# A change to a kernel

A Trainium2 kernel in Tile for eight cores. Each change is traced through the code before it is run; then its result is given, and at the end why.

## The inputs

From the reference program:

~~~python
kernel_name = 'mk_vit_tower_d1_tok_img1024_r4_1e751f'
~~~

The reference program's inputs, by name, type and shape, before any split over the cores:

~~~text
x: bfloat16 [2, 1, 1024, 256]
L0_tok_W1: bfloat16 [256, 128]
L0_tok_b1: bfloat16 [128]
L0_tok_W2: bfloat16 [128, 1]
L0_tok_b2: bfloat16 [1]
L0_attn_W_kv: bfloat16 [256, 64]
L0_attn_g_kv: bfloat16 [64]
L0_attn_W_kdec: bfloat16 [64, 256]
L0_attn_W_vdec: bfloat16 [64, 256]
L0_attn_W_q: bfloat16 [256, 128]
L0_attn_W_qdec: bfloat16 [128, 256]
L0_attn_W_krope: bfloat16 [256, 512]
L0_attn_W_qrope: bfloat16 [128, 512]
L0_attn_W_o: bfloat16 [256, 256]
L0_ffn_gate_weight: bfloat16 [8, 256]
L0_ffn_gate_up_proj: bfloat16 [8, 512, 256]
L0_ffn_down_proj: bfloat16 [8, 256, 256]
L0_ffn_similarity_matrix: bfloat16 [8, 8]
~~~

## The kernel

This version passes the check below. Parts that the changes do not touch are left out, as marked.

~~~python
import numpy as np
import concourse.bass as bass
from concourse import mybir
BF = mybir.dt.bfloat16
HF = mybir.dt.float16
F32 = mybir.dt.float32
U32 = mybir.dt.uint32
ALU = mybir.AluOpType
ACT = mybir.ActivationFunctionType
ENG = mybir.EngineType
AX = mybir.AxisListType
GROUPS = [list(range(8))]
def input_shard_spec():
    heads = ("core_b", "hbm")
    every = ("core_a", "core_b", "hbm")
    return {
        "x": ("core_a", None, None, None),
        "L0_attn_W_kdec": (None, heads),
        "L0_attn_W_vdec": (None, heads),
        "L0_attn_W_qdec": (None, heads),
        "L0_attn_W_krope": (None, heads),
        "L0_attn_W_qrope": (None, heads),
# ... lines 23 to 25 left out
def _rope_table():
    inv = 1.0 / 10000.0 ** (np.arange(0, 32, 2, dtype=np.float32) / 32)
    fr = np.outer(np.arange(1024, dtype=np.float32), inv)
    emb = np.concatenate([fr, fr], -1)
    cos = np.tile(np.cos(emb).T, (4, 1))
    sin = np.tile(np.sin(emb).T, (4, 1))
    return np.stack([cos, sin], 1).astype(np.float32)
def _pair_perms():
    p = np.zeros((128, 2, 2, 128), np.float32)
    for h in range(4):
        for d in range(32):
            dst = 64 * (h % 2) + d
            p[32 * h + d, h // 2, 0, dst] = 1.0
            if d < 16:
                p[32 * h + d + 16, h // 2, 1, dst] = -1.0
            else:
                p[32 * h + d - 16, h // 2, 1, dst] = 1.0
    return p.reshape(128, 512)
def drain(*gens):
    for g in gens:
        for _ in g:
            pass
def chain(*gens):
    for g in gens:
        yield from g
class Plan:
    RINGS = {"m": 2, "x": 1, "S": 2, "o": 1, "p": 4}
    LAT = 0.13
    def __init__(self):
        self.t = {}
        self.users = {}
    def add(self, name, eng, deps=(), fn=None, alloc=None, uses=(), at=0.0):
        assert name not in self.t, name
        deps = list(deps) + list(uses)
        self.t[name] = dict(eng=eng, deps=deps, fn=fn, alloc=alloc, uses=uses, at=at)
        if alloc:
            self.users.setdefault(name, []).append(name)
        for u in uses:
            self.users[u].append(name)
    def order(self):
        t = self.t
        succ = {n: [] for n in t}
        for n, v in t.items():
            for d in v["deps"]:
                succ[d].append(n)
        level = {}
        for n in reversed(list(t)):
            level[n] = min(t[n]["eng"].values()) + max([level[m] + self.LAT for m in succ[n]], default=0.0)
        end, free, rings, out = {}, {}, {k: [] for k in self.RINGS}, []
        on = {}
        todo = dict.fromkeys(t)
        def ring_free(k):
            held = rings[k]
            if len(held) < self.RINGS[k]:
                return 0.0
            us = self.users[held[-self.RINGS[k]]]
            return max(end[u] for u in us) + self.LAT if all(u in end for u in us) else None
        while todo:
            cand = []
            for n in todo:
                v = t[n]
                if any(d not in end for d in v["deps"]):
                    continue
                base, bank = v["at"], None
                if v["alloc"]:
                    opts = [(f, k) for k in v["alloc"] if (f := ring_free(k)) is not None]
                    if not opts:
                        continue
                    f, bank = min(opts, key=lambda o: o[0])
                    base = max(base, f)
                best = None
                for e, d in v["eng"].items():
                    st = max([base, free.get(e, 0.0)] + [end[x] + (0.0 if on[x] == e == "P" else self.LAT) for x in v["deps"]])
                    if best is None or st + d < best[0] + best[1]:
                        best = (st, d, e)
                cand.append((best[0], -level[n], n, best, bank))
            assert cand, ("stuck", list(todo)[:20], rings)
            first = min(c[0] for c in cand)
            st, _, n, (_, d, e), bank = min((c for c in cand if c[0] <= first + 0.02), key=lambda c: c[1])
            del todo[n]
            end[n], on[n] = st + d, e
            free[e] = st + d
            if bank:
                rings[bank].append(n)
            out.append((st, n, e, bank))
        self.end = end
        return out
    def emit(self):
        for _, n, e, bank in self.order():
            if self.t[n]["fn"]:
                self.t[n]["fn"](e, bank)
def kernel(tc, ins, outs):
    import ml_dtypes
    nc = tc.nc
    out = outs[0]
    x = ins["x"]
    SC = float(48.0 ** -0.5)
    eye = np.eye(128, dtype=np.float32)
    blk = np.kron(np.eye(2), np.ones((64, 64))).astype(np.float32)
    tri = -1.0e30 * np.tril(np.ones((128, 128), np.float32), -1)
    cb_d = nc.inline_tensor(np.concatenate([eye, blk, tri], 1).astype(ml_dtypes.bfloat16), name="consts_bf")
    ch_d = nc.inline_tensor(np.concatenate([eye, _pair_perms()], 1).astype(np.float16), name="consts_h")
    cs_d = nc.inline_tensor(_rope_table().astype(np.float16), name="rope_cs")
    cf = np.concatenate([eye, np.tile(np.arange(8, dtype=np.float32), (128, 1))], 1)
    cf_d = nc.inline_tensor(cf.astype(np.float32), name="consts_f32")
    bm = np.zeros((2, 128, 2), np.float32)
    bm[0, :, 0] = 1.0
    bm[1, :, 1] = 1.0
    bm_d = nc.inline_tensor(bm, name="batch_mask")
    with (
        tc.sbuf_pool(name="cst", bufs=1) as cst,
        tc.sbuf_pool(name="per", bufs=1) as per,
        tc.sbuf_pool(name="wrk", bufs=2) as wrk,
        tc.sbuf_pool(name="pp", bufs=4) as pp,
        tc.psum_pool(name="ps_s", bufs=2) as ps_s,
        tc.psum_pool(name="ps_o", bufs=1) as ps_o,
        tc.psum_pool(name="ps_m", bufs=2) as ps_m,
        tc.psum_pool(name="ps_x", bufs=1) as ps_x,
    ):
        def mtile(shape, dt=F32):
            return ps_m.tile(shape, dt, name="m", tag="m")
        def xtile(shape, dt=F32):
            return ps_x.tile(shape, dt, name="x", tag="x")
        def stile():
            return ps_s.tile([128, 2, 512], F32, name="s", tag="s")
        nc.scalar.preload_act_table_set("natural_log_exp_and_others")
        xs = [per.tile([128, 4, 256], BF, name=f"xs{c}") for c in range(2)]
        def load_x(c, lo, n, eng):
            r0 = c * 512 + lo * 128
            eng.dma_start(out=xs[c][:, lo:lo + n, :],
                          in_=x[0, 0, r0:r0 + 128 * n, :].rearrange("(t p) d -> p t d", p=128))
        load_x(0, 0, 2, nc.sync)
        cht = cst.tile([128, 640], HF, name="cht")
        nc.scalar.dma_start(out=cht[:], in_=ch_d[:, :])
        cbt = cst.tile([128, 384], BF, name="cbt")
        load_x(0, 2, 2, nc.sync)
        idb, blkones, trim = cbt[:, 0:128], cbt[:, 128:256], cbt[:, 256:384]
        idh = cht[:, 0:128]
        perm = cht[:, 128:640].rearrange("p (a b m) -> p a b m", a=2, b=2)
        w_q = cst.tile([128, 2, 128], BF, name="w_q")
        nc.scalar.dma_start(out=w_q[:], in_=ins["L0_attn_W_q"][:, :].rearrange("(k p) f -> p k f", p=128))
        w_kv = cst.tile([128, 2, 64], BF, name="w_kv")
        nc.sync.dma_start(out=w_kv[:], in_=ins["L0_attn_W_kv"][:, :].rearrange("(k p) f -> p k f", p=128))
        w_kr = cst.tile([128, 2, 128], BF, name="w_kr")
        nc.scalar.dma_start(out=w_kr[:], in_=ins["L0_attn_W_krope"][:, :].rearrange("(k p) f -> p k f", p=128))
        w_qr = cst.tile([128, 128], BF, name="w_qr")
        nc.sync.dma_start(out=w_qr[:], in_=ins["L0_attn_W_qrope"][:, :])
        cs = [cst.tile([128, 2, 512], HF, name=f"cs{c}") for c in range(2)]
        nc.scalar.dma_start(out=cs[0][:], in_=cs_d[:, :, 0:512])
        nc.sync.dma_start(out=cbt[:], in_=cb_d[:, :])
        w_kd0 = cst.tile([64, 64], BF, name="w_kd0")
        nc.gpsimd.dma_start(out=w_kd0[:], in_=ins["L0_attn_W_kdec"][:, :])
        w_qd0 = cst.tile([128, 64], BF, name="w_qd0")
        nc.gpsimd.dma_start(out=w_qd0[:], in_=ins["L0_attn_W_qdec"][:, :])
        gkv0 = cst.tile([128, 1], BF, name="gkv0")
        for hf in range(2):
            nc.gpsimd.dma_start(out=gkv0[64 * hf:64 * hf + 64, :], in_=ins["L0_attn_g_kv"][:].rearrange("(p o) -> p o", o=1))
        w_vd = cst.tile([64, 64], BF, name="w_vd")
        nc.gpsimd.dma_start(out=w_vd[:], in_=ins["L0_attn_W_vdec"][:, :])
        load_x(1, 0, 4, nc.sync)
        nc.sync.dma_start(out=cs[1][:], in_=cs_d[:, :, 512:1024])
        wgu = per.tile([128, 4, 256], BF, name="wgu")
        nc.sync.dma_start(out=wgu[:], in_=ins["L0_ffn_gate_up_proj"][0].rearrange("(t p) h -> p t h", p=128))
        wdn = per.tile([128, 2, 256], BF, name="wdn")
        nc.sync.dma_start(out=wdn[:], in_=ins["L0_ffn_down_proj"][0].rearrange("(t p) f -> p t f", p=128))
        gw = cst.tile([8, 256], BF, name="gw")
        nc.sync.dma_start(out=gw[:], in_=ins["L0_ffn_gate_weight"][:, :])
        pid = nc.sync.partition_id()
        bmask = cst.tile([128, 2], F32, name="bmask")
        nc.sync.dma_start(out=bmask[:], in_=bm_d[bass.ds(pid // 4, 1), :, :].rearrange("o p b -> (o p) b"))
        w_o = cst.tile([128, 2, 256], BF, name="w_o")
        nc.sync.dma_start(out=w_o[:], in_=ins["L0_attn_W_o"][:, :].rearrange("(k p) f -> p k f", p=128))
        xres = []
        for c in range(2):
            t = per.tile([128, 256], BF, name=f"xres{c}")
            nc.sync.dma_start(out=t[:], in_=x[0, 0, bass.ds((pid % 4) * 128 + c * 512, 128), :])
            xres.append(t)
        cft = cst.tile([128, 136], F32, name="cft")
        nc.sync.dma_start(out=cft[:], in_=cf_d[:, :])
        idf, iota8 = cft[:, 0:128], cft[:, 128:136]
        sim0 = cst.tile([8, 8], BF, name="sim0")
        nc.sync.dma_start(out=sim0[:], in_=ins["L0_ffn_similarity_matrix"][:, :])
        w_kd = cst.tile([64, 2, 2, 64], BF, name="w_kd")
        w_qd = cst.tile([128, 2, 2, 64], BF, name="w_qd")
        V = [per.tile([128, 4, 4, 17], HF, name=f"V{c}") for c in range(2)]
        KH = [per.tile([128, 4, 512], HF, name=f"KH{c}") for c in range(2)]
        zb = cst.tile([128, 512], BF, name="zb")
# ... lines 213 to 217 left out
        eps5 = cst.tile([128, 1], F32, name="eps5")
        nc.vector.memset(eps5[:], 1e-5)
        eps6 = cst.tile([128, 1], F32, name="eps6")
        nc.vector.memset(eps6[:], 1e-6)
        ones_f = cst.tile([128, 128], F32, name="ones_f")
        nc.vector.memset(ones_f[:], 1.0)
        e_base = cst.tile([128, 8], F32, name="e_base")
        nc.gpsimd.memset(e_base[:], float(np.e))
        mhalf = cst.tile([128, 2], F32, name="mhalf")
# ... lines 227 to 231 left out
        gkv = cst.tile([128, 1], F32, name="gkv")
# ... lines 233 to 235 left out
        wall = per.tile([128, 8, 1536], BF, name="wall")
        gateT = cst.tile([128, 2, 8], F32, name="gateT")
        gsum = cst.tile([128, 8], F32, name="gsum")
        idm = cst.tile([128, 2, 128], BF, name="idm")
        K1 = cst.tile([8, 8], F32, name="K1")
        K2 = cst.tile([8, 8], F32, name="K2")
        mine = per.tile([128, 1536], BF, name="wmine")
        def plan_experts(pl):
            tps = {}
            def et(n):
                tp = tps[n] = mtile([128, 512], BF)
                for t in range(4):
                    if n < 2:
                        src = wgu[:, t, 128 * n:128 * n + 128]
                    else:
                        src = wdn[:, t % 2, 128 * (t // 2):128 * (t // 2) + 128]
                    nc.tensor.transpose(tp[:, 128 * t:128 * t + 128], src, idb)
            def spread_wall(e, b):
                with tc.collective(replica_groups=GROUPS, shared_outs=[wall[:]], sems=1) as cc:
                    (sem,) = cc.sems
                    inc = cc.remote_dma_broadcast_einops(wall[:], mine[:], remote_sem=sem, repeat="R p f -> S p R f")
                    cc.wait_inc(sem, inc, acquire=[wall[:]])
# ... lines 258 to 262 left out
            def gt():
                tps["g"] = mtile([128, 2, 8], BF)
                for k in range(2):
                    nc.tensor.transpose(tps["g"][:, k, :], gw[:, 128 * k:128 * k + 128], idb[0:8, 0:8])
            def gate_ev():
                nc.vector.tensor_copy(gateT[:], tps["g"][:])
                for b in range(2):
                    nc.gpsimd.tensor_scalar(idm[:, b, :], idb, bmask[:, b:b + 1], None, op0=ALU.mult)
            def gp():
                tps["s"] = mtile([128, 8])
                for k in range(2):
                    nc.tensor.matmul(tps["s"][:], lhsT=ones_f[:], rhs=gateT[:, k, :], start=(k == 0), stop=(k == 1))
# ... lines 275 to 278 left out
        def gate_sum(gp):
            nc.vector.tensor_scalar(gsum[:], gp[:], -1.0, None, op0=ALU.mult)
            simf = cst.tile([8, 8], F32, name="simf")
            nc.gpsimd.tensor_copy(simf[:], sim0[:])
            nc.gpsimd.tensor_scalar(K1[:], simf[:], 0.7, None, op0=ALU.is_ge)
            nc.gpsimd.tensor_tensor(K1[:], K1[:], simf[:], op=ALU.mult)
            noti = cst.tile([8, 8], F32, name="noti")
            nc.gpsimd.tensor_scalar(noti[:], idf[0:8, 0:8], -1.0, 1.0, op0=ALU.mult, op1=ALU.add)
            nc.gpsimd.tensor_tensor(K1[:], K1[:], noti[:], op=ALU.mult)
            nc.gpsimd.tensor_scalar(noti[:], idf[0:8, 0:8], 1.0e30, None, op0=ALU.mult)
            nc.gpsimd.tensor_tensor(K1[:], K1[:], noti[:], op=ALU.add)
            nc.gpsimd.tensor_scalar(K2[:], idf[0:8, 0:8], 0.1, None, op0=ALU.mult)
        QP = [[per.tile([128, 512], HF, name=f"QP{c}{hp}") for hp in range(2)] for c in range(2)]
        def warm(n, cols=512):
            t = ps_o.tile([128, 512], F32, name="o", tag="o")
            for _ in range(n):
                nc.tensor.matmul(t[:, 0:cols], lhsT=zb[:, 0:128], rhs=zb[:, 0:cols], start=True, stop=True)
        class PhaseA:
            def __init__(self, c):
                self.c = c
                self.pr = {}
                for nm, shp, dt in (("st", [128, 4, 6], F32), ("mv", [128, 4, 2], F32), ("lv", [128, 4], F32),
                                    ("rs", [128, 4], F32), ("xn", [128, 4, 256], HF), ("xnT", [128, 2, 512], HF)):
                    setattr(self, nm, wrk.tile(shp, dt, name=nm))
            def stat(self, t):
                nc.vector.bn_stats(self.st[:, t, :], xs[self.c][:, t, :])
                nc.vector.bn_aggr(self.mv[:, t, :], self.st[:, t, :])
            def stats(self, hf):
                for t in (2 * hf, 2 * hf + 1):
                    self.stat(t)
            def rstd(self, hf, n=2):
                ts = slice(2 * hf, 2 * hf + n)
                nc.scalar.activation(self.lv[:, ts], self.mv[:, ts, 1], ACT.Ln, bias=eps5[:])
                nc.scalar.activation(self.rs[:, ts], self.lv[:, ts], ACT.Exp, scale=-0.5)
            def norm(self, hf, eng):
                for tt in (2 * hf, 2 * hf + 1):
                    eng.tensor_scalar(self.xn[:, tt, :], xs[self.c][:, tt, :], self.mv[:, tt, 0:1],
                                            self.rs[:, tt:tt + 1], op0=ALU.subtract, op1=ALU.mult)
            def trans_mm(self, hf):
                self.tp = getattr(self, "tp", {})
                tp = self.tp[hf] = mtile([128, 2, 256], HF)
                for t in range(2):
                    for k in range(2):
                        nc.tensor.transpose(tp[:, k, 128 * t:128 * t + 128],
                                            self.xn[:, 2 * hf + t, 128 * k:128 * k + 128], idh)
            def trans_ev(self, hf, act):
                (nc.scalar.copy if act else nc.vector.tensor_copy)(self.xnT[:, :, 256 * hf:256 * hf + 256], self.tp[hf][:])
            def qc_mm(self, dst):
                self.qcp = dst
                for k in range(2):
                    nc.tensor.matmul(self.qcp, lhsT=w_q[:, k, :], rhs=self.xnT[:, k, :], start=(k == 0), stop=(k == 1))
            def qc_ev(self, act):
                self.qc = wrk.tile([128, 512], HF, name="qc")
                (nc.scalar.copy if act else nc.vector.tensor_copy)(self.qc[:], self.qcp)
            def kv_mm(self):
                self.kvp = xtile([128, 256])
                for hf in range(2):
                    for k in range(2):
                        nc.tensor.matmul(self.kvp[64 * hf:64 * hf + 64, :], lhsT=w_kv[:, k, :],
                                         rhs=self.xnT[:, k, 256 * hf:256 * hf + 256], start=(k == 0), stop=(k == 1))
            def kv_sq(self):
                self.sq = wrk.tile([128, 256], BF, name="sq")
                nc.scalar.activation(self.sq[:], self.kvp[:], ACT.Square)
            def ss_mm(self, dst):
                self.ssp = dst
                nc.tensor.matmul(dst, lhsT=blkones, rhs=self.sq[:], start=True, stop=True)
            def kv_rms(self):
                lkv = wrk.tile([128, 256], F32, name="lkv")
                nc.scalar.activation(lkv[:], self.ssp, ACT.Ln, scale=1.0 / 64, bias=eps6[:])
                self.rkv = wrk.tile([128, 256], F32, name="rkv")
                nc.scalar.activation(self.rkv[:], lkv[:], ACT.Exp, scale=-0.5)
            def kv_norm(self):
                self.kvn = wrk.tile([64, 512], HF, name="kvn")
                for hf in range(2):
                    hs = slice(64 * hf, 64 * hf + 64)
                    nc.vector.scalar_tensor_tensor(self.kvn[:, 256 * hf:256 * hf + 256], self.kvp[hs, :],
                                                   gkv[hs, 0:1], self.rkv[hs, :], op0=ALU.mult, op1=ALU.mult)
            def rope_mm(self, name, a=None):
                a = mtile([128, 512])[:] if a is None else a
                ops = [(w_qr[:], self.qc[:])] if name == "q" else [(w_kr[:, k, :], self.xnT[:, k, :]) for k in range(2)]
                for i, (w, r) in enumerate(ops):
                    nc.tensor.matmul(a, lhsT=w, rhs=r, start=(i == 0), stop=(i == len(ops) - 1))
                setattr(self, "a" + name, a)
            def rope_t(self, name):
                t = wrk.tile([128, 2, 512], HF, name="t" + name)
                nc.vector.tensor_tensor(t[:], getattr(self, "a" + name).unsqueeze(1).broadcast_to([128, 2, 512]),
                                        cs[self.c][:], op=ALU.mult)
                setattr(self, "t" + name, t)
            def perms(self, name, hp, dst=None):
                t = getattr(self, "t" + name)
                pr = self.pr[name, hp] = mtile([128, 512])[:] if dst is None else dst
                for s in range(2):
                    nc.tensor.matmul(pr, lhsT=perm[:, hp, s, :], rhs=t[:, s, :], start=(s == 0), stop=False)
            def content(self, name, hp):
                wc = (w_qd if name == "q" else w_kd)[:, hp].rearrange("p b s -> p (b s)")
                rc = (self.qc if name == "q" else self.kvn)[:]
                nc.tensor.matmul(self.pr[name, hp], lhsT=wc, rhs=rc, start=False, stop=True)
            def pair_mm(self, name, hp, dst=None):
                self.perms(name, hp, dst)
                self.content(name, hp)
            def pair_ev(self, name, hp, act):
                pr = self.pr[name, hp]
                if name == "q":
                    (nc.scalar.copy if act else nc.vector.tensor_copy)(QP[self.c][hp][:], pr)
                else:
                    for hh in range(2):
                        self.k_ev(hp, hh, act)
            def k_ev(self, hp, hh, act):
                hs = slice(64 * hh, 64 * hh + 64)
                (nc.scalar.copy if act else nc.vector.tensor_copy)(KH[self.c][hs, 2 * hp + hh, :],
                                                                   self.pr["k", hp][hs, :])
            def vals_mm(self, vp):
                self.vp = vp
                for t in range(4):
                    nc.tensor.matmul(vp[:, t, :], lhsT=self.kvn[:, 128 * t:128 * t + 128], rhs=w_vd[:], start=True, stop=True)
            def vals_ev(self, act):
                (nc.scalar.copy if act else nc.vector.tensor_copy)(
                    V[self.c][:, :, :, 0:16], self.vp.rearrange("p t (h s) -> p t h s", h=4))
        def bank(k):
            return stile()[:, 0, :] if k == "S" else (xtile if k == "x" else mtile)([128, 512])[:]
        def plan_a(pl, c, X):
# ... lines 400 to 402 left out
            for t in range(4):
                add(n("st") + str(t), {"D": 0.47}, at=arrive[t // 2], fn=lambda e, b, t=t: X.stat(t))
            for hf in range(2):
                h = str(hf)
                add(n("rs") + h, {"A": 0.45}, [n("st") + str(2 * hf), n("st") + str(2 * hf + 1)], lambda e, b, hf=hf: X.rstd(hf))
                add(n("nm") + h, {"D": 0.52}, [n("rs") + h], lambda e, b, hf=hf: X.norm(hf, nc.vector))
                add(n("tr") + h, {"P": 0.26}, [n("nm") + h], lambda e, b, hf=hf: X.trans_mm(hf), alloc="m")
                add(n("xe") + h, {"D": 0.33, "A": 0.48}, fn=lambda e, b, hf=hf: X.trans_ev(hf, e == "A"), uses=[n("tr") + h])
            xe = [n("xe") + "0", n("xe") + "1"]
            any_ = ("m", "S") if c == 0 else ("m",)
            add(n("rk"), {"P": 0.53}, xe, lambda e, b: X.rope_mm("k", bank(b)), alloc=any_)
            add(n("kv"), {"P": 0.40}, xe, lambda e, b: X.kv_mm(), alloc="x")
            add(n("qc"), {"P": 0.53}, xe, lambda e, b: X.qc_mm(bank(b)), alloc=any_)
            add(n("tk"), {"D": 1.14}, fn=lambda e, b: X.rope_t("k"), uses=[n("rk")], at=15.5)
            add(n("qv"), {"A": 0.48, "D": 0.60}, fn=lambda e, b: X.qc_ev(e == "A"), uses=[n("qc")])
            add(n("sq"), {"A": 0.27}, fn=lambda e, b: X.kv_sq(), uses=[n("kv")])
            add(n("ss"), {"P": 0.13}, [n("sq")], lambda e, b: X.ss_mm(bank(b)[:, 0:256]), alloc=any_)
            add(n("rq"), {"P": 0.26}, [n("qv")], lambda e, b: X.rope_mm("q", bank(b)), alloc=any_)
            add(n("rm"), {"A": 0.82}, fn=lambda e, b: X.kv_rms(), uses=[n("ss")])
            add(n("tq"), {"D": 1.14}, fn=lambda e, b: X.rope_t("q"), uses=[n("rq")])
            add(n("kn"), {"D": 0.80}, [n("rm")], lambda e, b: X.kv_norm(), uses=[n("kv")])
            for hp in range(2):
                h = str(hp)
                add(n("pq") + h, {"P": 0.79}, [n("tq")], lambda e, b, hp=hp: X.pair_mm("q", hp, bank(b)), alloc=any_)
                add(n("eq") + h, {"A": 0.48, "D": 0.60}, fn=lambda e, b, hp=hp: X.pair_ev("q", hp, e == "A"), uses=[n("pq") + h])
                add(n("pk") + h, {"P": 0.79}, [n("tk"), n("kn")], lambda e, b, hp=hp: X.pair_mm("k", hp, bank(b)), alloc=any_)
                add(n("ek") + h, {"A": 0.96, "D": 1.20}, fn=lambda e, b, hp=hp: X.pair_ev("k", hp, e == "A"), uses=[n("pk") + h])
            add(n("va"), {"P": 0.20}, [n("kn")], lambda e, b: X.vals_mm(bank(b)[:, 0:256].rearrange("p (t f) -> p t f", t=4)), alloc=any_)
            add(n("ve"), {"A": 0.26, "D": 0.33}, fn=lambda e, b: X.vals_ev(e == "A"), uses=[n("va")])
        oh1 = [per.tile([128, 9], F32, name=f"oh{g}") for g in range(2)]
        rcv = [per.tile([128, 8, 64], HF, name=f"rcv{c}") for c in range(2)]
        class Attn:
            def __init__(self, c):
                self.c = c
                self.nk = 4 * (c + 1)
                self.units = [(i, hp) for b in range(c + 1) for hp in range(2) for i in range(4 * b, 4 * b + 4)]
                self.ss, self.p, self.o = {}, {}, None
            def off(self, u):
                i = self.units[u][0]
                return 128 * (i % 4) if i // 4 == self.c else 0
            def scores(self, u):
                c = self.c
                i, hp = self.units[u]
                ci, ti, off = i // 4, i % 4, self.off(u)
                s = self.ss[u] = stile()
                for hh in range(2):
                    diag = ci == c
                    if diag:
                        nc.tensor.matmul(s[:, hh, off:off + 128], lhsT=idb, rhs=trim, start=True, stop=False,
                                         skip_group_check=True)
                    nc.tensor.matmul(s[:, hh, off:512], lhsT=KH[ci][:, 2 * hp + hh, 128 * ti:128 * ti + 128],
                                     rhs=QP[c][hp][:, off:512], start=not diag, stop=True, skip_group_check=True)
            def exp(self, u):
                off = self.off(u)
                p = self.p[u] = pp.tile([128, 2, 512], BF, name="p", tag="p")
                nc.scalar.activation(p[:, :, off:512], self.ss.pop(u)[:, :, off:512], ACT.Exp, scale=SC)
            def pv(self, u):
                i, hp = self.units[u]
                ci, ti = i // 4, i % 4
                if u == 0:
                    self.o = ps_o.tile([128, 16, 17], F32, name="o", tag="o")
                    attn_o[self.c] = self.o
                p = self.p.pop(u)
                for qt in range(self.off(u) // 128, 4):
                    for hh in range(2):
                        h = 2 * hp + hh
                        nc.tensor.matmul(self.o[:, 4 * qt + h, :], lhsT=p[:, hh, 128 * qt:128 * qt + 128],
                                         rhs=V[ci][:, ti, h, :], start=(u == 0 and qt == 0 and hh == 0),
                                         stop=(i == self.nk - 1), skip_group_check=True)
            def run(self):
                for u in range(len(self.units)):
                    self.scores(u)
                    self.exp(u)
                    self.pv(u)
            def plan(self, pl):
                c = self.c
                n = lambda s, u: f"{s}{c}_{u}"
                for u, (i, hp) in enumerate(self.units):
                    ci = i // 4
                    w = 512 - self.off(u)
                    deps = [f"eq{c}{hp}", f"ek{ci}{hp}"]
                    pl.add(n("sc", u), {"P": 0.00052 * (2 * w + (256 if ci == c else 0))}, deps,
                           lambda e, b, u=u: self.scores(u), alloc="S")
                    prev = [n("ex", u - 1)] if u else ([f"ex0_7"] if c else [])
                    pl.add(n("ex", u), {"A": 0.07 + 0.00081 * 2 * w}, prev, lambda e, b, u=u: self.exp(u), alloc="p",
                           uses=[n("sc", u)])
                    more = dict(alloc="o") if u == 0 else dict()
                    pl.add(n("pv", u), {"P": 0.025 * 2 * (w // 128)}, [f"ve{ci}"], lambda e, b, u=u: self.pv(u),
                           uses=[n("ex", u)] + ([n("pv", 0)] if u else []), **more)
        attn_o, attn_den = {}, {}
        def health(c):
            ok = wrk.tile([128, 16], F32, name="ok")
            nc.vector.tensor_scalar(ok[:], attn_den[c], 1e-18, None, op0=ALU.is_ge)
            nc.vector.scalar_tensor_tensor(ok[:], attn_den[c], 1e18, ok[:], op0=ALU.is_le, op1=ALU.mult)
            nc.vector.reduce_sum(oh1[c][:, 8:9], ok[:], axis=AX.X)
        snd = [per.tile([128, 8, 64], HF, name=f"snd{c}") for c in range(2)]
        def reciprocals(c):
            rcp = per.tile([128, 16], F32, name=f"rcp{c}")
            nc.vector.reciprocal(rcp[:], attn_o[c][:, :, 16])
            attn_den[c] = rcp[:]
        def send_o(c):
            for b in range(2):
                nc.vector.tensor_tensor(
                    snd[c][:, 4 * b:4 * b + 4, :].rearrange("p t (h d) -> p (t h) d", h=4), attn_o[c][:, :, 0:16],
                    attn_den[c].unsqueeze(2).broadcast_to([128, 16, 16]), op=ALU.mult)
        def exchange_o(c):
            with tc.collective(replica_groups=GROUPS, shared_outs=[rcv[c][:]], sems=1) as cc:
                (sem,) = cc.sems
                inc = cc.remote_dma_broadcast_einops(rcv[c][:], snd[c][:], remote_sem=sem, rearrange="R p S f -> S p R f")
                cc.wait_inc(sem, inc, acquire=[rcv[c][:]])
        hres = [per.tile([128, 256], F32, name=f"h{g}") for g in range(2)]
        xT = [per.tile([128, 2, 128], BF, name=f"x2T{g}") for g in range(2)]
        aT = [per.tile([8, 128], F32, name=f"aT{g}") for g in range(2)]
        keep = {}
        class Post:
            def __init__(self, g):
                self.g = g
            def tmm(self):
                g = self.g
                tp = self.tp = mtile([128, 2, 128])
                for k in range(2):
                    for b in range(2):
                        nc.tensor.matmul(tp[:, k, :], lhsT=rcv[g][:, 4 * b + 2 * k:4 * b + 2 * k + 2, :].rearrange("p r f -> p (r f)"),
                                         rhs=idm[:, b, :], start=(b == 0), stop=(b == 1))
            def tev(self, act):
                self.attT = wrk.tile([128, 2, 128], HF, name="attT")
                (nc.scalar.copy if act else nc.vector.tensor_copy)(self.attT[:], self.tp[:])
            def omm(self):
                op = self.op = xtile([128, 256])
                nc.tensor.matmul(op[:], lhsT=idb, rhs=xres[self.g][:], start=True, stop=False)
                for k in range(2):
                    nc.tensor.matmul(op[:], lhsT=self.attT[:, k, :], rhs=w_o[:, k, :], start=False, stop=(k == 1))
            def hmm(self):
                hp_ = self.hp = mtile([128, 2, 128])
                for m in range(2):
                    ms = slice(128 * m, 128 * m + 128)
                    nc.tensor.matmul(hp_[:, m, :], lhsT=xres[self.g][:, ms], rhs=idb, start=True, stop=False)
                    for k in range(2):
                        nc.tensor.matmul(hp_[:, m, :], lhsT=w_o[:, k, ms], rhs=self.attT[:, k, :], start=False, stop=(k == 1))
            def stats(self):
                st = wrk.tile([128, 6], F32, name="st2")
                self.mv = wrk.tile([128, 2], F32, name="mv2")
                nc.vector.bn_stats(st[:], self.op[:])
                nc.vector.bn_aggr(self.mv[:], st[:])
                ve = wrk.tile([128, 1], F32, name="ve")
                nc.vector.tensor_scalar(ve[:], self.mv[:, 1:2], 1e-5, None, op0=ALU.add)
                self.rs = wrk.tile([128, 1], F32, name="rs2")
                nc.gpsimd.tensor_tensor(self.rs[:], ve[:], mhalf[:, 0:1], op=ALU.pow)
            def hev(self, act):
                self.hT = wrk.tile([128, 2, 128], F32, name="hT")
                (nc.scalar.copy if act else nc.vector.tensor_copy)(self.hT[:], self.hp[:])
            def lmm(self):
                self.lp = mtile([128, 8])
                for k in range(2):
                    nc.tensor.matmul(self.lp[:], lhsT=self.hT[:, k, :], rhs=gateT[:, k, :], start=(k == 0), stop=(k == 1))
            def norm(self):
                self.xn = wrk.tile([128, 256], BF, name="xn2")
                nc.vector.tensor_scalar(self.xn[:], self.op[:], self.mv[:, 0:1], self.rs[:], op0=ALU.subtract, op1=ALU.mult)
            def keep_h(self, act):
                (nc.scalar.copy if act else nc.vector.tensor_copy)(hres[self.g][:], self.op[:])
            def xmm(self):
                self.xp = mtile([128, 2, 128], BF)
                for k in range(2):
                    nc.tensor.transpose(self.xp[:, k, :], self.xn[:, 128 * k:128 * k + 128], idb)
            def xev(self, act):
                (nc.scalar.copy if act else nc.vector.tensor_copy)(xT[self.g][:], self.xp[:])
            def router(self):
                g = self.g
                lg = wrk.tile([128, 8], F32, name="lg")
                nc.vector.scalar_tensor_tensor(lg[:], gsum[:], self.mv[:, 0:1], self.lp[:], op0=ALU.mult, op1=ALU.add)
                m8 = wrk.tile([128, 8], F32, name="m8")
                i8 = wrk.tile([128, 8], U32, name="i8")
                nc.vector.max(m8[:], lg[:])
                nc.vector.max_index(i8[:], m8[:], lg[:])
                idx = wrk.tile([128, 2], F32, name="idx")
                nc.vector.tensor_copy(idx[:], i8[:, 0:2])
                nc.vector.tensor_scalar(oh1[g][:, 0:8], iota8, idx[:, 0:1], None, op0=ALU.is_equal)
                keep[g] = (m8, idx, self.rs)
            def run(self):
                for f in (self.tmm, lambda: self.tev(False), self.omm, self.hmm, self.stats, lambda: self.hev(False),
                          self.lmm, self.norm, lambda: self.keep_h(True), self.xmm, lambda: self.xev(False), self.router):
                    f()
# ... lines 585 to 600 left out
        def weights_tanh(g):
            m8, idx, rs = keep[g]
            d = per.tile([128, 1], F32, name="wd")
            nc.vector.tensor_scalar(d[:], m8[:, 1:2], m8[:, 0:1], rs[:, 0:1], op0=ALU.subtract, op1=ALU.mult)
            dm = wrk.tile([128, 8], F32, name="dm")
            nc.vector.tensor_scalar(dm[:], m8[:], m8[:, 0:1], rs[:, 0:1], op0=ALU.subtract, op1=ALU.mult)
            ex = per.tile([128, 8], F32, name="exc")
            nc.gpsimd.tensor_tensor(ex[:], e_base[:], dm[:], op=ALU.pow)
            keep["ex"] = ex
            yield
            th = wrk.tile([128, 1], F32, name="th")
            nc.scalar.activation(th[:], d[:], ACT.Tanh, scale=0.5)
            yield
            w2 = wrk.tile([128, 2], F32, name="w2")
            for k, sg in ((1, 0.5), (0, -0.5)):
                nc.vector.tensor_scalar(w2[:, k:k + 1], th[:], sg, 0.5, op0=ALU.mult, op1=ALU.add)
            a2 = wrk.tile([128, 8], F32, name="a2")
            nc.vector.tensor_scalar(a2[:], iota8, idx[:, 1:2], w2[:, 1:2], op0=ALU.is_equal, op1=ALU.mult)
            nc.vector.scalar_tensor_tensor(A_w[g][:], oh1[g][:, 0:8], w2[:, 0:1], a2[:], op0=ALU.mult, op1=ALU.add)
            yield
        def clip_check(g):
            ex = keep["ex"]
            sm = wrk.tile([128, 1], F32, name="sm")
            nc.vector.reduce_sum(sm[:], ex[:], axis=AX.X)
            s2 = wrk.tile([128, 1], F32, name="s2")
            nc.vector.tensor_tensor(s2[:], ex[:, 0:1], ex[:, 1:2], op=ALU.add)
            fine = wrk.tile([128, 1], F32, name="fine")
            nc.vector.scalar_tensor_tensor(fine[:], sm[:], 1e-12, s2[:], op0=ALU.mult, op1=ALU.is_le)
            nc.vector.tensor_tensor(oh1[g][:, 8:9], oh1[g][:, 8:9], fine[:], op=ALU.mult)
        A_w = [per.tile([128, 8], F32, name=f"A{g}") for g in range(2)]
        aTb = per.tile([8, 128], BF, name="aTb")
        cbc = per.tile([128, 8, 128], BF, name="cbc")
        cps = {}
        def spread_mm(half):
            cp = cps[half] = mtile([128, 4, 128])
            for e in range(4):
                ee = 4 * half + e
                nc.tensor.matmul(cp[:, e, :], lhsT=idb[0:8, ee:ee + 1].broadcast_to([8, 128]), rhs=aTb[:],
                                 start=True, stop=True)
        def spread_ev(half, act):
            (nc.scalar.copy if act else nc.vector.tensor_copy)(cbc[:, 4 * half:4 * half + 4, :], cps[half][:])
        def weights(g, turned):
            m8, idx, rs = keep[g]
            dm = wrk.tile([128, 8], F32, name="dm")
            nc.vector.tensor_scalar(dm[:], m8[:], m8[:, 0:1], rs[:, 0:1], op0=ALU.subtract, op1=ALU.mult)
            ex = wrk.tile([128, 8], F32, name="ex")
            if g == 0:
                yield
                nc.scalar.activation(ex[:], dm[:], ACT.Exp)
            else:
                nc.gpsimd.tensor_tensor(ex[:], e_base[:], dm[:], op=ALU.pow)
            yield
            sm = wrk.tile([128, 1], F32, name="sm")
            nc.vector.reduce_sum(sm[:], ex[:], axis=AX.X)
            s2 = wrk.tile([128, 1], F32, name="s2")
            nc.vector.tensor_tensor(s2[:], ex[:, 0:1], ex[:, 1:2], op=ALU.add)
            dn = wrk.tile([128, 1], F32, name="dn")
            nc.vector.scalar_tensor_tensor(dn[:], sm[:], 1e-12, s2[:], op0=ALU.mult, op1=ALU.max)
            rd = wrk.tile([128, 1], F32, name="rd")
            nc.vector.reciprocal(rd[:], dn[:])
            w2 = wrk.tile([128, 2], F32, name="w2")
            nc.vector.tensor_scalar(w2[:], ex[:, 0:2], rd[:, 0:1], None, op0=ALU.mult)
            a2 = wrk.tile([128, 8], F32, name="a2")
            nc.vector.tensor_scalar(a2[:], iota8, idx[:, 1:2], w2[:, 1:2], op0=ALU.is_equal, op1=ALU.mult)
            a = A_w[g]
            nc.vector.scalar_tensor_tensor(a[:], oh1[g][:, 0:8], w2[:, 0:1], a2[:], op0=ALU.mult, op1=ALU.add)
            yield
            ap_ = mtile([8, 128])
            nc.tensor.transpose(ap_[:], a[:], idf)
            yield
            nc.vector.tensor_copy(turned[:], ap_[:])
            yield
        call = per.tile([8, 8, 9], F32, name="call")
        R = per.tile([8, 8], F32, name="Rmap")
        flag = per.tile([1, 2], U32, name="flag")
        cst_cp = {}
        def counts_mm():
            cp = cst_cp[0] = mtile([8, 9])
            for g in range(2):
                nc.tensor.matmul(cp[:], lhsT=ones_f[:, 0:8], rhs=oh1[g][:], start=(g == 0), stop=(g == 1))
        def counts_ev():
            cnt = per.tile([8, 9], F32, name="cnt")
            nc.vector.tensor_copy(cnt[:], cst_cp[0][:])
            with tc.collective(replica_groups=GROUPS, shared_outs=[call[:]], sems=1) as cc:
                (sem,) = cc.sems
                inc = cc.remote_dma_broadcast_einops(call[:], cnt[:], remote_sem=sem, repeat="R p f -> S p R f")
                cc.wait_inc(sem, inc, acquire=[call[:]])
        def reroute():
            tot = wrk.tile([8, 9], F32, name="tot")
            nc.vector.reduce_sum(tot[:], call[:].rearrange("p r f -> p f r"), axis=AX.X)
            sm = wrk.tile([8, 8], F32, name="simm")
            nc.vector.scalar_tensor_tensor(sm[:], tot[:, 0:8], 0.5, K1[:], op0=ALU.is_gt, op1=ALU.mult)
            nc.vector.tensor_tensor(sm[:], sm[:], K2[:], op=ALU.add)
            b8 = wrk.tile([8, 8], F32, name="b8")
            bi = wrk.tile([8, 8], U32, name="bi")
            nc.vector.max(b8[:], sm[:])
            nc.vector.max_index(bi[:], b8[:], sm[:])
            bj = wrk.tile([8, 1], F32, name="bj")
            nc.vector.tensor_copy(bj[:], bi[:, 0:1])
            nc.vector.tensor_scalar(R[:], iota8[0:8, :], bj[:, 0:1], None, op0=ALU.is_equal)
            yield
        def checks():
            tot = wrk.tile([8, 9], F32, name="tot")
            nc.vector.reduce_sum(tot[:], call[:].rearrange("p r f -> p f r"), axis=AX.X)
            nc.vector.tensor_scalar(tot[:, 8:9], tot[:, 8:9], -(8.0 * 2 * 128 * 16 - 1), None, op0=ALU.add)
            mn = wrk.tile([8, 1], F32, name="mn")
            nc.vector.tensor_reduce(mn[:], tot[:], axis=AX.X, op=ALU.min)
            nc.vector.tensor_scalar(flag[:, 0:1], tot[0:1, 8:9], 0.5, None, op0=ALU.is_lt)
            nc.vector.tensor_scalar(flag[:, 1:2], mn[0:1, :], 0.5, None, op0=ALU.is_lt)
        cw = [per.tile([128, 8], BF, name=f"cw{g}") for g in range(2)]
        def combine_w(g):
            cp = mtile([128, 8])
            nc.tensor.matmul(cp[:], lhsT=aT[g][:], rhs=R[:], start=True, stop=True)
            nc.vector.tensor_copy(cw[g][:], cp[:])
            yield
        ob = [per.tile([128, 256], BF, name=f"ob{g}") for g in range(2)]
        class Moe:
            def __init__(self, g, ys):
                self.g, self.ys, self.t, self.hm, self.yp, self.sg, self.u = g, ys, {}, {}, {}, {}, {}
            def gu(self, j):
                t = self.t[j] = stile()
                for ee in range(2):
                    for ft in range(4):
                        for k in range(2):
                            c0 = 512 * k + 128 * ft
                            nc.tensor.matmul(t[:, ee, 128 * ft:128 * ft + 128], lhsT=wall[:, 2 * j + ee, c0:c0 + 128],
                                             rhs=xT[self.g][:, k, :], start=(k == 0), stop=(k == 1))
            def act(self, j):
                self.sg[j] = wrk.tile([128, 2, 256], BF, name="sg")
                nc.scalar.activation(self.sg[j][:], self.t[j][:, :, 0:256], ACT.Silu)
            def up(self, j, act):
                self.u[j] = wrk.tile([128, 2, 256], BF, name="up")
                (nc.scalar.copy if act else nc.vector.tensor_copy)(self.u[j][:], self.t[j][:, :, 256:512])
            def mul(self, j):
                self.hm[j] = wrk.tile([128, 2, 256], BF, name="hm")
                nc.vector.tensor_tensor(self.hm[j][:], self.sg[j][:], self.u[j][:], op=ALU.mult)
            def fold(self, j):
                f = wrk.tile([128, 2, 256], BF, name="sgc")
                nc.vector.tensor_tensor(f[:].rearrange("p e (t n) -> p e t n", t=2),
                                        self.sg[j][:].rearrange("p e (t n) -> p e t n", t=2),
                                        cbc[:, 2 * j:2 * j + 2, :].unsqueeze(2).broadcast_to([128, 2, 2, 128]), op=ALU.mult)
                self.sg[j] = f
            def down_all(self, j):
                if j == 0:
                    self.acc = ps_o.tile([128, 256], F32, name="o", tag="o")
                for ee in range(2):
                    for kf in range(2):
                        c0 = 1024 + 256 * kf
                        nc.tensor.matmul(self.acc[:], lhsT=self.hm[j][:, ee, 128 * kf:128 * kf + 128],
                                         rhs=wall[:, 2 * j + ee, c0:c0 + 256], start=(j == 0 and ee == 0 and kf == 0),
                                         stop=(j == 3 and ee == 1 and kf == 1))
            def take(self, j):
                g = self.g
                for ee in range(2):
                    e = 2 * j + ee
                    dst = ob[g] if e == 7 else hres[g]
                    nc.vector.scalar_tensor_tensor(dst[:], self.yp[j][:, ee, :], A_w[g][:, e:e + 1], hres[g][:],
                                                   op0=ALU.mult, op1=ALU.add)
            def down(self, j):
                yp = self.yp[j] = mtile([128, 2, 256])
                for ee in range(2):
                    for kf in range(2):
                        c0 = 1024 + 256 * kf
                        nc.tensor.matmul(yp[:, ee, :], lhsT=self.hm[j][:, ee, 128 * kf:128 * kf + 128],
                                         rhs=wall[:, 2 * j + ee, c0:c0 + 256], start=(kf == 0), stop=(kf == 1))
            def save(self, j):
                nc.scalar.copy(self.ys[:, 2 * j:2 * j + 2, :], self.yp[j][:])
        def finish(g, ob):
            oall = per.tile([128, 8, 256], BF, name=f"oall{g}")
            with tc.collective(replica_groups=GROUPS, shared_outs=[oall[:]], sems=1) as cc:
                (sem,) = cc.sems
                inc = cc.remote_dma_broadcast_einops(oall[:], ob[:], remote_sem=sem, repeat="R p f -> S p R f")
                cc.wait_inc(sem, inc, acquire=[oall[:]])
            ov = out[:, :, :].rearrange("b (c j p) d -> c p b j d", c=2, p=128)[g]
            iv = oall[:].rearrange("p (b j) d -> p b j d", b=2)
            for b, eng in ((0, nc.sync), (1, nc.scalar if g == 1 else nc.sync)):
                eng.dma_start(out=ov[:, b], in_=iv[:, b])
        ys = per.tile([128, 8, 256], BF, name="ys")
        def true_max():
            onesb = cst.tile([2, 512], HF, name="onesb")
            nc.vector.memset(onesb[:], 1024.0)
            mx = per.tile([128, 2, 4, 4], F32, name="mx")
            for c in range(2):
                for qt in range(4):
                    for h in range(4):
                        lhs = QP[c][h // 2][:, 128 * qt:128 * qt + 128]
                        s = stile()
                        for ci in range(c + 1):
                            n = 512 if ci < c else 128 * (qt + 1)
                            nc.tensor.matmul(s[:, ci, 0:n], lhsT=lhs, rhs=KH[ci][:, h, 0:n], start=True, stop=(ci < c),
                                             skip_group_check=True)
                        nc.tensor.matmul(s[:, c, n - 128:n], lhsT=trim, rhs=idb, start=False, stop=True,
                                         skip_group_check=True)
                        m2 = wrk.tile([128, 2], F32, name="m2")
                        for ci in range(c + 1):
                            n = 512 if ci < c else 128 * (qt + 1)
                            nc.vector.tensor_reduce(m2[:, ci:ci + 1], s[:, ci, 0:n], axis=AX.X, op=ALU.max)
                        if c == 1:
                            nc.vector.tensor_tensor(mx[:, c, qt, h:h + 1], m2[:, 0:1], m2[:, 1:2], op=ALU.max)
                        else:
                            nc.vector.tensor_copy(mx[:, c, qt, h:h + 1], m2[:, 0:1])
            hl = per.tile([128, 32, 2], HF, name="hl")
            ms = wrk.tile([128, 32], F32, name="ms")
            mf = ms[:]
            nc.vector.tensor_scalar(mf, mx[:].rearrange("p c t h -> p (c t h)"), 1.0 / 1024, None, op0=ALU.mult)
            hi = wrk.tile([128, 32], HF, name="mhi")
            nc.vector.tensor_copy(hi[:], mf)
            nc.vector.tensor_scalar(hl[:, :, 0], hi[:], -1.0, None, op0=ALU.mult)
            nc.vector.tensor_tensor(hl[:, :, 1], hi[:], mf, op=ALU.subtract)
            tp = mtile([64, 128], HF)
            nc.tensor.transpose(tp[:], hl[:].rearrange("p a b -> p (a b)"), idh)
            mt = per.tile([64, 128], HF, name="mt")
# ... lines 813 to 820 left out
        def shifted():
            true_max()
            for c in range(2):
                Attn(c).run()
                reciprocals(c)
                send_o(c)
                exchange_o(c)
                health(c)
        def general():
# ... lines 830 to 835 left out
            for g in range(2):
                m = Moe(g, ys)
                for j in range(4):
                    m.gu(j)
                    m.act(j)
                    m.up(j, True)
                    m.mul(j)
                    m.down(j)
# ... lines 844 to 846 left out
        def diag(g):
            dg = wrk.tile([128, 8, 128], BF, name="dg")
            nc.vector.tensor_tensor(dg[:], idb.unsqueeze(1).broadcast_to([128, 8, 128]),
                                    cw[g][:].unsqueeze(2).broadcast_to([128, 8, 128]), op=ALU.mult)
            return dg
        def combine(g, ys, dg):
            cp = mtile([128, 256])
            for e in range(8):
                nc.tensor.matmul(cp[:], lhsT=dg[:, e, :], rhs=ys[:, e, :], start=(e == 0), stop=(e == 7))
            nc.vector.tensor_tensor(ob[g][:], cp[:], hres[g][:], op=ALU.add)
            finish(g, ob[g])
        with tc.manual_schedule(engines={ENG.PE, ENG.Activation, ENG.DVE}):
# ... lines 859 to 864 left out
            for c in range(2):
                at = Attn(c)
                at.plan(pl)
                last = f"pv{c}_{len(at.units) - 1}"
                pvs = [f"pv{c}_{u}" for u in range(len(at.units))]
                pl.add(f"rcp_{c}", {"D": 0.18}, pvs[1:], uses=pvs[:1], fn=lambda e, b, c=c: reciprocals(c))
                pl.add(f"snd_{c}", {"D": 0.68}, [f"rcp_{c}"], uses=pvs[:1], fn=lambda e, b, c=c: send_o(c))
# ... lines 872 to 893 left out
            for g in range(2):
                m = ms[g]
                for j in range(4):
# ... lines 897 to 899 left out
                    add(n("ac"), {"A": 0.48}, ["tab"], uses=[n("gu")], fn=lambda e, b, m=m, j=j: m.act(j))
                    add(n("up"), {"A": 0.48, "D": 0.6}, uses=[n("gu")], fn=lambda e, b, m=m, j=j: m.up(j, e == "A"))
                    pre = [n("ac")]
                    if g == 0:
                        add(n("fo"), {"D": 0.34}, [n("ac"), f"spe{j // 2}"], lambda e, b, m=m, j=j: m.fold(j))
                        pre = [n("fo")]
                    add(n("mu"), {"D": 0.34}, pre + [n("up")], lambda e, b, m=m, j=j: m.mul(j))
                    if g == 0:
                        add(n("dn"), {"P": 0.54}, [n("mu")] + ([n("dn", j - 1)] if j else []),
# ... lines 909 to 931 left out
~~~

## The check

Each version is built for the chip and then run in the instruction-level simulator with its race detector on. The run must end, and the outputs must be finite and agree with the reference within bounds. A version can fail by a data race, a semaphore race, a deadlock, NaN or inf, wrong values, a read of memory that it has not written, or a refusal by the build. The simulator fills memory that was never written with NaN and refuses most reads of bytes that still belong to an earlier tile. Tile gives a tile its slot at its first write; tiles of one tag take their slots in the order in which the code first writes them, while other ready work may be reordered; a deadlock over slots is found when the kernel is built.

## Change 1, to the kernel above

~~~diff
--- before.py
+++ after.py
@@ -101,7 +101,9 @@
                 cand.append((best[0], -level[n], n, best, bank))
             assert cand, ("stuck", list(todo)[:20], rings)
             first = min(c[0] for c in cand)
-            st, _, n, (_, d, e), bank = min((c for c in cand if c[0] <= first + 0.02), key=lambda c: c[1])
+            pick = min((c for c in cand if c[0] <= first + 0.02), key=lambda c: c[1])
+            late = pick[0] + min(0.35, 0.6 * pick[3][1])
+            st, _, n, (_, d, e), bank = min((c for c in cand if c[3][2] == pick[3][2] and c[0] <= late), key=lambda c: c[1])
             del todo[n]
             end[n], on[n] = st + d, e
             free[e] = st + d
@@ -480,10 +482,11 @@
                 for u, (i, hp) in enumerate(self.units):
                     ci = i // 4
                     w = 512 - self.off(u)
-                    deps = [f"eq{c}{hp}", f"ek{ci}{hp}"]
+                    deps = [f"eq{c}{hp}", f"ek{ci}{hp}"] + ([n("ex", u - 2)] if u > 1 else [])
                     pl.add(n("sc", u), {"P": 0.00052 * (2 * w + (256 if ci == c else 0))}, deps,
                            lambda e, b, u=u: self.scores(u), alloc="S")
                     prev = [n("ex", u - 1)] if u else ([f"ex0_7"] if c else [])
+                    prev += [n("pv", u - 4)] if u > 3 else []
                     pl.add(n("ex", u), {"A": 0.07 + 0.00081 * 2 * w}, prev, lambda e, b, u=u: self.exp(u), alloc="p",
                            uses=[n("sc", u)])
                     more = dict(alloc="o") if u == 0 else dict()
~~~

### Trace

1. Hunk 1 replaces the selection in `Plan.order`. `pick` is the old choice, `late` adds up to 0.35 to its start, and the final choice is the highest level on the same engine starting by `late`. It touches the order of `out` and through it `rings` (m 2, x 1, S 2, o 1, p 4). Hunk 2 adds `ex(u-2)` to the deps of `sc(u)`. It then adds `pv(u-4)` to the deps of `ex(u)`. No tile shape, semaphore or instruction is edited.

2. Tuple layout: a candidate is `(best[0], -level[n], n, best, bank)` with `best = (st, d, e)`. So `pick[3][1]` is the duration and `pick[3][2]` the engine. For `sc0_0`, w = 512, the duration is 0.00052*1280 = 0.67, so `late` is start + 0.35. For `ss`, 0.13 gives 0.078. `pick` meets both conditions of its own filter, so the second `min` never sees an empty list.

3. Can a later-starting choice be emitted before its producer? A candidate is dropped by `if any(d not in end for d in v["deps"])`, and `uses` are folded into `deps`. Every emission is therefore still after its declared producers. `st` is no longer monotone along `out`, but `emit` walks `out` in decision order, not in time order, and `end` and `free` are set from the chosen tuple.

4. Can two PSUM tiles then want one slot in the wrong order? `ring_free` looks at `held[-self.RINGS[k]]` and returns None unless `all(u in end for u in us)`. For S, the third tile is allowed only once every user of the first is in `out`. `rings[bank].append(n)` happens in the same order as the tile call in `fn`. So every ring slot waits only on instructions already written earlier.

5. New names: at u = 2, `ex0_0` was added two trips earlier; at u = 7, `ex0_5`; for c = 1 at u = 15, `ex1_13`. `pv(u-4)`: u = 4 gives `pv0_0`, u = 15 gives `pv1_11`. All are inserted before their reader, which the reversed pass computing `level` needs; u = 0 and 1, and u up to 3, skip the terms.

6. Does a cycle arise? `sc(u)` needs `ex(u-2)`, which needs `sc(u-2)`, `ex(u-3)` and `pv(u-6)`. `pv(u-4)` needs `ex(u-4)`, `pv(0)` and `ve`. All indices fall, and `ve` comes from phase A. `pv1_0` needs ring "o", held until `snd_0` is in `out`; `ex1_4` then waits for `pv1_0`, exactly what four p slots required already. `snd_0` depends only on chunk 0's `pv` tasks. Acyclic.

7. Could both S slots be taken by tiles whose `ex` cannot run? Within a chunk only u-1 and u can be ahead of `ex(u-2)`, so two slots suffice. Across chunks, `sc1_0` and `sc1_1` have no `ex` term while `ex1_0` needs `ex0_7`. When held is `sc0_5, sc0_6`, the slot opens with `ex0_5`, and `sc0_7` becomes ready at that same time with a higher level, since `ex0_7` precedes `ex1_0`. Trouble would need `eq10` well before `eq01` or `ek01`; those carry higher levels, and the lookahead favours levels. Unlikely, though the printed lines do not exclude it outright.

8. The `wrk` tags (bufs=2) are not modelled by `RINGS`. Phase A and `Post` use most names once per chunk, two in all. `sg`, `up` and `hm` are used per j. `act(2)` takes `sg` of j = 0, read by `fold(0)`, which needs `spe0`. Were `spe0` behind `act(2)` on ACT, the wait would close a loop. `gu(2)` needs `ac`0 and `up`0 in `out`, but not `mu`0. The ordering between the weights chain and `ac` is in left-out lines; on levels the weights chain of group 0 feeds every fold and ranks high, so the new rule tends to advance it.

9. Numerics: `pv` clears the bank bits only at u = 0, qt = 0, hh = 0, and all other `pv` tasks have `n("pv", 0)` in `uses`. The Trainium skill's PSUM page says matmuls without that flag add or overwrite per bit, so later order within the bank is free. For g == 0, `dn` is chained on `dn(j-1)`. A changed copy engine writes the same dtype.

10. All cores build the same order, since the plan depends on no partition id, so collectives keep one order across cores. Lines 859 to 931 are partly left out, so undeclared dependencies there cannot be examined.

11. Weighing: no certain fault. The riskiest access is `act(2)` reusing `sg`; on printed lines only priority, not a dep, guards it. The PSUM rings are closed by `all(u in end for u in us)`. The forecast is a pass, with a build deadlock as the main alternative.

Verdict before the run: it passes the check (chance of passing: 77 in 100).

### Result

The version deadlocked.

~~~text
concourse.bass_interp.DeadlockException: Deadlock detected!
Tile up_1042 (needed by I-1043, InstTensorCopy from kernel.py::736) is waiting for a slot of tag 'up' (without tag= or offset=, a tile's tag is its name) of pool 'wrk' (bufs=2); all of that tag's slots are held by up_1001, up_904.
Tile s_1053 (needed by I-1054, InstMatmult from kernel.py::729) is waiting for a slot of tag 's' (without tag= or offset=, a tile's tag is its name) of pool 'ps_s' (bufs=2); all of that tag's slots are held by s_1019, s_971.
If the tiles on a line above must be live at the same time, raise bufs= for their tag or give some of them another tag.
Core 0, ins I-1050, InstTensorCopy from kernel.py::736 deadlocked waiting for instruction I-1043, InstTensorCopy from kernel.py::736 to start in instruction I-1050
Core 0, ins I-1052, InstActivation from kernel.py::733 deadlocked waiting for instruction I-1050, InstTensorCopy from kernel.py::736 to complete in instruction I-1052
Core 0, ins I-1052, InstActivation from kernel.py::733 deadlocked waiting for instruction I-1043, InstTensorCopy from kernel.py::736 to start in instruction I-1052
Core 0, ins I-1055, InstMatmult from kernel.py::729 deadlocked waiting for instruction I-1054, InstMatmult from kernel.py::729 to start in instruction I-1055
Core 0, ins I-1056, InstMatmult from kernel.py::729 deadlocked waiting for instruction I-1055, InstMatmult from kernel.py::729 to start in instruction I-1056
Core 0, ins I-1059, InstMatmult from kernel.py::729 deadlocked waiting for instruction I-1055, InstMatmult 
~~~

## Trying a fix

Step 8 noted that `RINGS` leaves out the `wrk` tags, but followed only `sg`. The message (its last line is cut) says up_1042, first written by I-1043, finds both `up` slots held by up_904 and up_1001. `mul` frees a slot, and it runs on DVE in emitted order. The task `up` depends on `gu` alone, so a third `up` can be emitted before the `mul` that frees the first; I-1050, the activation I-1052 and s_1053 stall behind it. Hunk 1's lookahead on levels likely set this order off. A repair must make the plan count these slots in any order over g and j. `sg`, written by `act`, and `sgc`, written by `fold`, carry the same slip; `hm` needs `dn` of j - 2, nameable from printed lines for g == 0.

~~~diff
--- before.py
+++ after.py
@@ -50,5 +50,5 @@
         yield from g
 class Plan:
-    RINGS = {"m": 2, "x": 1, "S": 2, "o": 1, "p": 4}
+    RINGS = {"m": 2, "x": 1, "S": 2, "o": 1, "p": 4, "g": 2, "u": 2, "f": 2}
     LAT = 0.13
     def __init__(self):
@@ -901,11 +901,12 @@
                     add(n("gu"), {"P": 1.07}, ["wall", f"xev_{g}"] + ([n("gu", j - 1)] if j else []),
                         lambda e, b, m=m, j=j: m.gu(j), alloc="S")
-                    add(n("ac"), {"A": 0.48}, ["tab"], uses=[n("gu")], fn=lambda e, b, m=m, j=j: m.act(j))
-                    add(n("up"), {"A": 0.48, "D": 0.6}, uses=[n("gu")], fn=lambda e, b, m=m, j=j: m.up(j, e == "A"))
+                    add(n("ac"), {"A": 0.48}, ["tab"], uses=[n("gu")], fn=lambda e, b, m=m, j=j: m.act(j), alloc="g")
+                    add(n("up"), {"A": 0.48, "D": 0.6}, uses=[n("gu")], fn=lambda e, b, m=m, j=j: m.up(j, e == "A"), alloc="u")
                     pre = [n("ac")]
                     if g == 0:
-                        add(n("fo"), {"D": 0.34}, [n("ac"), f"spe{j // 2}"], lambda e, b, m=m, j=j: m.fold(j))
+                        add(n("fo"), {"D": 0.34}, [f"spe{j // 2}"], lambda e, b, m=m, j=j: m.fold(j), alloc="f", uses=[n("ac")])
                         pre = [n("fo")]
-                    add(n("mu"), {"D": 0.34}, pre + [n("up")], lambda e, b, m=m, j=j: m.mul(j))
+                    add(n("mu"), {"D": 0.34}, [n("dn", j - 2)] if g == 0 and j > 1 else [],
+                        lambda e, b, m=m, j=j: m.mul(j), uses=pre + [n("up")])
                     if g == 0:
                         add(n("dn"), {"P": 0.54}, [n("mu")] + ([n("dn", j - 1)] if j else []),
~~~

A third `up`, `ac` or `fo` is now offered only once the readers of the tile two places back are in `out`, whichever group it belongs to, so the emitted order no longer puts a slot's wait before its release. New risks are the planner's `stuck` assertion if rings block one another, and left-out lines where `add` may differ from `pl.add`. `hm` of g == 1 and other `wrk` tags stay unmodelled. A pass is more likely than not. Chance of passing: 77 in 100.

The patched version deadlocked.

~~~text
concourse.bass_interp.DeadlockException: Deadlock detected!
Tile sg_1104 (needed by I-1105, InstActivation from kernel.py::733) is waiting for a slot of tag 'sg' (without tag= or offset=, a tile's tag is its name) of pool 'wrk' (bufs=2); all of that tag's slots are held by sg_1030, sg_1079.
Tile hm_1083 (needed by I-1084, InstTensorTensor from kernel.py::739) is waiting for a slot of tag 'hm' (without tag= or offset=, a tile's tag is its name) of pool 'wrk' (bufs=2); all of that tag's slots are held by hm_1028, hm_1060.
If the tiles on a line above must be live at the same time, raise bufs= for their tag or give some of them another tag.
Core 0, ins I-1103, InstTensorTensor from kernel.py::742 deadlocked waiting for instruction I-1084, InstTensorTensor from kernel.py::739 to start in instruction I-1103
[cut]
~~~

### A second try, on top of the first

The run shows that the first patch fell short: no `up` tile waits any more, but `hm`, which it guarded only inside g == 0, does. The message, cut after I-1103, says hm_1083, first written by `mul` in I-1084, finds both slots held by hm_1028 and hm_1060. I-1103, a `fold`, waits behind I-1084, and the activation I-1105 for a slot of `sg`. `fold` serves group 0 only, so likely the groups interleave: two `hm` tiles may precede one of the other group, while the matmuls that free a slot stand on PE behind a stalled one. The dep on `dn` of j - 2 cannot see this. The plan must count `hm` over both groups. The readers of group 1 are left out, so `succ` names them. With `dn` chained, group 0 also needs its `mu` tasks in order.

~~~diff
--- before.py
+++ after.py
@@ -50,5 +50,5 @@
         yield from g
 class Plan:
-    RINGS = {"m": 2, "x": 1, "S": 2, "o": 1, "p": 4, "g": 2, "u": 2, "f": 2}
+    RINGS = {"m": 2, "x": 1, "S": 2, "o": 1, "p": 4, "g": 2, "u": 2, "f": 2, "h": 2}
     LAT = 0.13
     def __init__(self):
@@ -79,5 +79,6 @@
             if len(held) < self.RINGS[k]:
                 return 0.0
-            us = self.users[held[-self.RINGS[k]]]
+            old = held[-self.RINGS[k]]
+            us = self.users[old] + ([m for m in succ[old] if self.t[m]["alloc"] != "h"] if k == "h" else [])
             return max(end[u] for u in us) + self.LAT if all(u in end for u in us) else None
         while todo:
@@ -907,6 +908,6 @@
                         add(n("fo"), {"D": 0.34}, [f"spe{j // 2}"], lambda e, b, m=m, j=j: m.fold(j), alloc="f", uses=[n("ac")])
                         pre = [n("fo")]
-                    add(n("mu"), {"D": 0.34}, [n("dn", j - 2)] if g == 0 and j > 1 else [],
-                        lambda e, b, m=m, j=j: m.mul(j), uses=pre + [n("up")])
+                    add(n("mu"), {"D": 0.34}, [n("mu", j - 1)] if g == 0 and j else [],
+                        lambda e, b, m=m, j=j: m.mul(j), uses=pre + [n("up")], alloc="h")
                     if g == 0:
                         add(n("dn"), {"P": 0.54}, [n("mu")] + ([n("dn", j - 1)] if j else []),
~~~

A third `mu` of either group is now offered only after every matmul task that reads the tile two places back is in `out`; the filter on `alloc` keeps the next `mu` from counting as a reader. A wait on an `hm` slot then points only at earlier instructions. Risks are the `stuck` assertion when rings cross the chains of `mu` and `dn`, a left-out reader that does not name `mu` directly, and another unmodelled tag. A pass is favoured. Chance of passing: 75 in 100.

The patched version passed the check.

The pass confirms that counting the slots of `sg`, `up`, `sgc` and `hm` in the plan cures the fault for the check; the patched version was not run on a chip. It does not show that each ring, or the new order of group 0's `mu` tasks, is needed. That order gives up freedom among them. The `hm` ring counts only readers that declare `mu` directly, and group 1's are left out. Other `wrk` tags, such as `dm`, stay uncounted. The first try says that a repair "must" count the slots in the plan, but the message also names raising `bufs=`.

## Why change 1 failed

Under `manual_schedule` an engine keeps the order that `Plan` wrote, so a last reader on the same engine has to be emitted before the first write that takes its tile's slot. A last reader on another engine may be emitted later, but neither it nor anything ahead of it on its own engine may wait for that write. Before the change no printed dependency ensured this for `up` or `hm`; on the printed lines only the order that the planner produced protected them. For `hm` the rule crosses engines: the readers are matmuls on PE and the writer runs on DVE, and both groups share the two slots, so a dependency inside one group does not suffice.

On a chip. The build stops while the instructions are being ordered, so no program exists and nothing reaches a chip.

The trace in hindsight. Step 8 went wrong. It saw that `wrk` tags "are not modelled by `RINGS`" and that `gu(2)` needs `ac`0 and `up`0 "but not `mu`0", which is the hole. It then followed only `sg` and the weights chain, and relied on levels to keep the order safe.

Levels rank only tasks that are already candidates, and under the new rule only those starting by `late`. A `mul` waits for `pre + [n("up")]`, and for g = 0 also for `fo` and `spe`. An `up` needs only `uses=[n("gu")]`. So a third `up` may be chosen before the first `mul` is a candidate.

Tracing `self.u[j] = wrk.tile(...)` to its one reader in `mul`, with both able to sit on "D", would have shown the possible cycle before the run. The same walk from `self.hm[j]` to `down_all` and `down`, over both groups, would have shown the second one. Whether the schedule takes either needs the costs simulated.

Step 11 therefore named the wrong tile: `sg` instead of `up`. Its remark that "only priority, not a dep" guards the reuse holds for `up` and, on the printed lines, for `hm` as well. The patched version counts all of these tags in the plan.

Two smaller slips did not decide the outcome. Step 3 says that `st` is "no longer" monotone, but the old window `first + 0.02` already allowed small steps back. Step 7 is off by one: `sc(u)` now comes after `ex(u-2)`, so the score tiles of that chunk written before `ex(u-2)` and still unread can only be those of u-2 and u-1, for which two slots do suffice.

To carry over. When a change alters how a planner orders instructions on engines under manual schedule, list every rotating tag the planner does not model. For each, check over all groups that share the tag that the slots are enough, or that a dependency or a ring in the plan puts the last reader of an old tile before the first write that reuses its slot. Failing both, check that neither that reader nor anything ahead of it on its own engine can wait for that write.
